# A change to a kernel

A Trainium2 kernel in Tile for eight cores. Each change is traced through the code before it is run; then its result is given, and at the end why.

## The inputs

From the reference program:

~~~python
kernel_name = 'mk_xattn_ffn_d1_seqx_r4_c909bc'
~~~

The reference program's inputs, by name, type and shape, before any split over the cores:

~~~text
x: bfloat16 [8, 256, 512]
ctx_2048: bfloat16 [8, 256, 512]
L0_xattn_Wq: bfloat16 [256, 256]
L0_xattn_bq: bfloat16 [256]
L0_xattn_Wk: bfloat16 [256, 256]
L0_xattn_bk: bfloat16 [256]
L0_xattn_Wv: bfloat16 [256, 256]
L0_xattn_bv: bfloat16 [256]
L0_xattn_Wo: bfloat16 [256, 256]
L0_xattn_bo: bfloat16 [256]
L0_ffn_rms_weight: bfloat16 [512]
L0_ffn_router_w: bfloat16 [512, 8]
L0_ffn_w_gate: bfloat16 [8, 512, 256]
L0_ffn_w_up: bfloat16 [8, 512, 256]
L0_ffn_w_down: bfloat16 [8, 256, 512]
L0_ffn_sw_gate: bfloat16 [512, 256]
L0_ffn_sw_up: bfloat16 [512, 256]
L0_ffn_sw_down: bfloat16 [256, 512]
~~~

## The kernel

This version passes the check below.

~~~python
import contextlib
import concourse.bass as bass
from concourse import mybir
from concourse.masks import make_identity
from concourse.replica_groups import get_hbm_peer
F32 = mybir.dt.float32
BF = mybir.dt.bfloat16
ACT = mybir.ActivationFunctionType
ALU = mybir.AluOpType
PAIR = ("core_a", "core_b")
C, T, E, F = 256, 512, 8, 256
EN = mybir.EngineType
ORDERED = {EN.PE, EN.Activation, EN.DVE, EN.SP, EN.Pool}
SHIFT = 64.0
CHANNEL = 35.75
QMAX, KSUM = 7.0, 80.0
RC_MAX = 1e29
CAP = 64
GROUPS = [list(range(8))]
def input_shard_spec():
    spec = {"x": (PAIR, None, None), "ctx_2048": (PAIR, None, None)}
    for n in ("Wq", "Wk", "Wv", "Wo"):
        spec["L0_xattn_" + n] = ("hbm", None)
    for n in ("bq", "bk", "bv", "bo"):
        spec["L0_xattn_" + n] = ("hbm",)
    return spec
def kernel(tc, ins, outs):
    nc = tc.nc
    out = outs[0]
    with tc.sbuf_pool(name="sb", bufs=1) as sb, tc.psum_pool(name="ps", bufs=1) as ps, tc.manual_schedule(engines=ORDERED):
        tiles = {}
        def sbt(shape, dt, name):
            if name not in tiles:
                tiles[name] = sb.tile(shape, dt, name=name)
            return tiles[name]
        def bank(name, tag="mm", dt=F32, shape=(128, T)):
            return ps.tile(list(shape), dt, name=name, tag=tag, bufs={"s": 3, "av": 1, "mm": 1}[tag])
        stack = contextlib.ExitStack()
        x_sb = [sbt([128, 2, T], BF, f"x_sb{b}") for b in range(2)]
        c_sb = [sbt([128, 2, T], BF, f"c_sb{b}") for b in range(2)]
        xo = sbt([128, 2, T], BF, "xo")
        wn = {k: sbt([128, C], BF, "wn_" + k) for k in "qkvo"}
        brow = sbt([2, C], BF, "brow")
        brow2 = sbt([2, T], BF, "brow2")
        warm = sbt([128, T], BF, "warm")
        nc.vector.memset(warm[:], 0.0)
        nc.vector.memset(brow[:], 0.0)
        ones = sbt([128, 1], BF, "ones")
        nc.gpsimd.memset(ones[:], 1.0)
        nc.vector.memset(brow2[:], 0.0)
        by_head = sbt([128, 128], BF, "by_head")
        nc.vector.memset(by_head[:], 0.0)
        for h in range(4):
            nc.vector.memset(by_head[32 * h : 32 * h + 32, 32 * h : 32 * h + 32], 1.0)
        pm = sbt([128, 2, 2], F32, "pm")
        for j, v in enumerate((1.0 / CHANNEL, -1.0 / CHANNEL, 1e-20, -1e-20)):
            nc.vector.memset(pm[:, j // 2, j % 2 : j % 2 + 1], v)
        def rows(ap):
            return ap.rearrange("(a p) t -> p a t", p=128)
        def load_w(eng, k):
            return eng.dma_start(out=wn[k][:], in_=ins["L0_xattn_W" + k][:, :])
        def row1(n):
            return ins[n][:].rearrange("(o c) -> o c", o=1)
        def behind(d, prior):
            tc.add_manual_dep(d.ins, prior.ins.name, mybir.DependencyInfo(mybir.DependencyClass.Sync, mybir.DependencyReason.DATA), reason="bulk loads behind urgent ones")
        for ct in range(2):
            nc.sync.dma_start(out=x_sb[0][:, ct], in_=ins["x"][0, ct * 128 : ct * 128 + 128, :])
        load_w(nc.sync, "k")
        nc.sync.dma_start(out=c_sb[0][:], in_=rows(ins["ctx_2048"][0]))
        load_w(nc.sync, "q")
        load_w(nc.sync, "v")
        ident = sbt([128, 128], BF, "ident")
        for j, n in enumerate(("L0_xattn_bq", "L0_xattn_bk")):
            nc.gpsimd.dma_start(
                out=brow[j : j + 1, 0:C].rearrange("o (h k) -> o h k", k=32)[:, :, 0:16],
                in_=ins[n][:].rearrange("(o h k) -> o h k", o=1, k=16),
            )
        make_identity(nc, ident[:])
        mhalf = sbt([128, 2], F32, "mhalf")
        nc.gpsimd.memset(mhalf[:], -0.5)
        nc.sync.dma_start(out=x_sb[1][:], in_=rows(ins["x"][1]))
        nc.sync.dma_start(out=c_sb[1][:], in_=rows(ins["ctx_2048"][1]))
        load_w(nc.sync, "o")
        rw = sbt([128, 4, E], BF, "rw")
        wg = sbt([128, 9, 4, F], BF, "wg")
        wu = sbt([128, 9, 4, F], BF, "wu")
        wd = sbt([128, 9, 2, T], BF, "wd")
        nc.sync.dma_start(out=wg[:, 8], in_=rows(ins["L0_ffn_sw_gate"][:, :]))
        nc.sync.dma_start(out=wu[:, 8], in_=rows(ins["L0_ffn_sw_up"][:, :]))
        member = nc.sync.partition_id() % 2
        for b in range(2):
            nc.sync.dma_start(out=xo[:, b], in_=ins["x"][b, bass.ds(member * 128, 128), :])
        nc.sync.dma_start(out=rw[:], in_=rows(ins["L0_ffn_router_w"][:, :]))
        for e0 in range(0, 8, 2):
            for n, t in (("L0_ffn_w_gate", wg), ("L0_ffn_w_up", wu)):
                nc.sync.dma_start(out=t[:, e0 : e0 + 2], in_=ins[n][e0 : e0 + 2].rearrange("e (a p) f -> p e a f", p=128))
        def load_down(prior):
            behind(nc.sync.dma_start(out=wd[:, 8], in_=rows(ins["L0_ffn_sw_down"][:, :])), prior)
            for e0 in range(0, 8, 2):
                nc.sync.dma_start(out=wd[:, e0 : e0 + 2], in_=ins["L0_ffn_w_down"][e0 : e0 + 2].rearrange("e (a p) f -> p e a f", p=128))
        bqk = sbt([128, 2, 2], F32, "bqk")
        bvo = sbt([128, 2], F32, "bvo")
        rmsw = sbt([128, 4], F32, "rmsw")
        v_sb = [sbt([128, 4, 8, 17], BF, f"v_sb{b}") for b in range(2)]
        upto = sbt([128, 128], BF, "upto")
        slots = sbt([128, E, CAP], BF, "slots")
        wcomb = [sbt([128, 128], BF, f"wcomb{b}") for b in range(2)]
        sel = sbt([128, 8, 128], BF, "sel")
        wqT = sbt([128, 2, 2, 4, 32], BF, "wqT")
        wkT = sbt([128, 2, 2, 4, 32], BF, "wkT")
        wvT = sbt([128, 2, 128], BF, "wvT")
        woT = sbt([128, 2, 128], BF, "woT")
        nc.vector.memset(wkT[:, :, :, :, 16:32], 0.0)
        nc.vector.memset(wqT[:, :, :, :, 16:32], 0.0)
        def transpose_w(name, dst, padded, eng, tag):
            pt = bank("wt_ps", tag, BF, (128, 2, 128))
            for ct in range(2):
                nc.tensor.transpose(pt[:, ct], wn[name][:, ct * 128 : ct * 128 + 128], ident[:])
            if padded:
                o = dst[:, :, :, :, 0:16].rearrange("p a g h k -> p a (g h) k")
                i = pt[:].rearrange("p a (gh k) -> p a gh k", k=16)
            else:
                o, i = dst[:], pt[:]
            if eng == "act":
                nc.scalar.copy(out=o, in_=i)
            else:
                nc.vector.tensor_copy(out=o, in_=i)
        xn = x_sb
        ln = {}
        def ln1_stats(b, cts=(0, 1)):
            st = sbt([128, 2, 6], F32, f"st1_{b}")
            mv = sbt([128, 2, 2], F32, f"mv1_{b}")
            ve = sbt([128, 2], F32, f"ve1_{b}")
            r = sbt([128, 2], F32, f"r1_{b}")
            for ct in cts:
                nc.vector.bn_stats(out=st[:, ct], in_=x_sb[b][:, ct])
                nc.vector.bn_aggr(out=mv[:, ct], in_=st[:, ct])
                nc.gpsimd.tensor_scalar(out=ve[:, ct : ct + 1], in0=mv[:, ct, 1:2], scalar1=1e-5, scalar2=None, op0=ALU.add)
                nc.gpsimd.tensor_tensor(out=r[:, ct : ct + 1], in0=ve[:, ct : ct + 1], in1=mhalf[:, 0:1], op=ALU.pow)
            ln[b] = mv, r
        def ln1_apply(b):
            mv, r = ln[b]
            for ct in range(2):
                nc.vector.tensor_scalar(out=xn[b][:, ct], in0=x_sb[b][:, ct], scalar1=mv[:, ct, 0:1], scalar2=r[:, ct : ct + 1], op0=ALU.subtract, op1=ALU.mult)
        qT = [sbt([128, 2, T], BF, f"qT{b}") for b in range(2)]
        kT = [sbt([128, 2, T], BF, f"kT{b}") for b in range(2)]
        pq = {}
        def proj_qk(b, g, j, eng, tag, pre=0):
            src, w = ((xn, wqT), (c_sb, wkT))[j]
            p = pq[b, g, j] = bank("qk_ps", tag)
            for _ in range(pre):
                nc.tensor.matmul(p[:], lhsT=warm[:, 0:128], rhs=warm[:], start=True, stop=True)
            for ct in range(2):
                nc.tensor.matmul(p[:], lhsT=w[:, ct, g].rearrange("p h k -> p (h k)"), rhs=src[b][:, ct], start=ct == 0, stop=ct == 1)
            if eng:
                evac_qk(b, g, j, eng)
        def first_qk(j):
            src, w = ((xn, wqT), (c_sb, wkT))[j]
            p = pq["first", j] = [bank("qk2_ps", tg) for tg in (("s", "s"), ("s", "mm"))[j]]
            for ct in range(2):
                for hf in ((1, 0), (0, 1))[j]:
                    nc.tensor.matmul(p[hf][:, 0:C], lhsT=w[:, ct, 0].rearrange("p h k -> p (h k)"), rhs=src[0][:, ct, hf * C : hf * C + C], start=ct == 0, stop=ct == 1)
        qc = [sbt([128, 2, T], BF, f"qc{b}") for b in range(2)]
        q0 = sbt([128, T], BF, "q0")
        k0 = sbt([128, 128], BF, "k0")
        ka = sbt([128, 128], BF, "ka")
        kmx = sbt([128, 4], F32, "kmx")
        qmx = sbt([128, 4], F32, "qmx")
        k0mx = sbt([128, 1], F32, "k0mx")
        X = mybir.AxisListType.X
        def largest(out_ap, in_ap):
            nc.vector.tensor_reduce(out=out_ap, in_=in_ap, axis=X, op=ALU.max, apply_absolute_value=True)
        def limits(b, g):
            i = 2 * b + g
            largest(kmx[:, i : i + 1], kT[b][:, g])
            lim = sbt([128, 2], F32, f"lim{i}")
            nc.vector.scalar_tensor_tensor(out=lim[:], in0=pm[:, 0], scalar=kmx[:, i : i + 1], in1=pm[:, 1], op0=ALU.mult, op1=ALU.add)
            nc.vector.reciprocal(lim[:], lim[:])
        def hold(b, g):
            lim = sbt([128, 2], F32, f"lim{2 * b + g}")
            nc.vector.tensor_scalar(out=qc[b][:, g], in0=qT[b][:, g], scalar1=lim[:, 0:1], scalar2=lim[:, 1:2], op0=ALU.min, op1=ALU.max)
        def first_k():
            p, bias = pq["first", 1], bqk[:, 1, 0:1]
            nc.scalar.activation(ka[:], p[0][:, 0:128], ACT.Abs, bias=bias)
            nc.scalar.activation(kT[0][:, 0, 0:128], p[0][:, 0:128], ACT.Identity, bias=bias)
        def first_q():
            p, dst, bias = pq["first", 0], qT[0], bqk[:, 0, 0:1]
            bs = bank("bs_ps", "av", F32, (128, 128))
            nc.tensor.matmul(bs[:], lhsT=by_head[:], rhs=ka[:], start=True, stop=True)
            nc.scalar.activation(dst[:, 0, 0:C], p[0][:, 0:C], ACT.Identity, bias=bias)
            nc.vector.tensor_scalar(out=dst[:, 0, C:T], in0=p[1][:, 0:C], scalar1=bias, scalar2=None, op0=ALU.add)
            nc.vector.scalar_tensor_tensor(out=k0[:], in0=bs[:], scalar=KSUM, in1=kT[0][:, 0, 0:128], op0=ALU.is_le, op1=ALU.mult)
            nc.vector.tensor_scalar(out=q0[:], in0=dst[:, 0], scalar1=QMAX, scalar2=-QMAX, op0=ALU.min, op1=ALU.max)
            p, bias = pq["first", 1], bqk[:, 1, 0:1]
            nc.scalar.activation(kT[0][:, 0, 128:C], p[0][:, 128:C], ACT.Identity, bias=bias)
            nc.scalar.activation(kT[0][:, 0, C:T], p[1][:, 0:C], ACT.Identity, bias=bias)
            nc.vector.tensor_reduce(out=k0mx[:], in_=bs[:], axis=X, op=ALU.max)
        def evac_qk(b, g, j, eng):
            p, dst = pq[b, g, j], (qT, kT)[j]
            bias = bqk[:, j, g : g + 1]
            cut = {"act": T, "dve": 0, "both": 264}[eng]
            if cut:
                nc.scalar.activation(dst[b][:, g, 0:cut], p[:, 0:cut], ACT.Identity, bias=bias)
            if cut < T:
                nc.vector.tensor_scalar(out=dst[b][:, g, cut:], in0=p[:, cut:], scalar1=bias, scalar2=None, op0=ALU.add)
        def proj_v(b, tag):
            p = bank("v_ps", tag, F32, (128, 4, 128))
            for st in range(4):
                for ct in range(2):
                    nc.tensor.matmul(p[:, st], lhsT=c_sb[b][:, ct, st * 128 : st * 128 + 128], rhs=wvT[:, ct], start=st == 0 and ct == 0, stop=ct == 1, skip_group_check=True)
            nc.vector.tensor_copy(out=v_sb[b][:, :, :, 0:16], in_=p[:].rearrange("p s (h k) -> p s h k", k=16))
        o_sb = [sbt([128, 4, 8, 16], BF, f"o_sb{b}") for b in range(2)]
        p_sb, a_ps, sc = {}, {}, {}
        rcs = sbt([128, 64 + 6 + 16], F32, "rcs")
        def scores(n):
            b, g, st = n // 8, n // 4 % 2, n % 4
            if st == 0:
                p_sb[b, g] = sb.tile([128, 4, 4, T], BF, name="p_sb", tag="p_sb", bufs=2)
            s2 = [bank("s_ps", "s", F32, (128, 2, T)) for _ in range(2)]
            for h in range(4):
                nc.tensor.matmul(
                    s2[h // 2][:, h % 2],
                    lhsT=(kT[b][32 * h : 32 * h + 32, g, st * 128 : st * 128 + 128] if n else k0[32 * h : 32 * h + 32]),
                    rhs=(qc[b][32 * h : 32 * h + 32, g] if n else q0[32 * h : 32 * h + 32]),
                    start=True,
                    stop=True,
                )
            sc[n] = s2
        def exps(n, units=(0, 1)):
            b, g, st = n // 8, n // 4 % 2, n % 4
            s2 = sc[n]
            for i in units:
                nc.scalar.activation(p_sb[b, g][:, st, 2 * i : 2 * i + 2], s2[i][:], ACT.Exp, bias=-SHIFT, scale=0.25)
        def av(n):
            b, g, st = n // 8, n // 4 % 2, n % 4
            if st == 0:
                a_ps[b, g] = bank("av_ps", "av", F32, (128, 4, 4, 17))
            a = a_ps[b, g]
            for h in range(4):
                for tt in range(4):
                    nc.tensor.matmul(
                        a[:, tt, h],
                        lhsT=p_sb[b, g][:, st, h, tt * 128 : tt * 128 + 128],
                        rhs=v_sb[b][:, st, 4 * g + h],
                        start=st == 0 and h == 0 and tt == 0,
                        stop=st == 3,
                        skip_group_check=True,
                    )
        def o_evac(b, g):
            a = a_ps[b, g]
            i = 16 * (2 * b + g)
            rc = rcs[:, i : i + 16].rearrange("p (a b c) -> p a b c", a=4, c=1)
            nc.vector.tensor_scalar(out=rc, in0=a[:, :, :, 16:17], scalar1=1e-37, scalar2=None, op0=ALU.max)
            nc.vector.reciprocal(rc, rc)
            nc.vector.tensor_tensor(out=o_sb[b][:, :, 4 * g : 4 * g + 4], in0=a[:, :, :, 0:16], in1=rc.to_broadcast([128, 4, 4, 16]), op=ALU.mult)
        oT = [sbt([128, T], BF, f"oT{b}") for b in range(2)]
        peer = [sbt([128, T], BF, f"peer{b}") for b in range(2)]
        gath = {n: sbt([128, 8, w], BF, "g_" + n) for n, w in (("a", T + 2), ("b0", C), ("b1", C))}
        links = {}
        def gather(dst, src, slot):
            cc = links["cc"]
            recv = cc.sems[slot]
            cc.remote_dma_broadcast_einops(dst[:], src[:], remote_sem=recv, repeat="R p f -> S p R f")
            cc.wait_inc(recv, 16, acquire=[dst[:]])
        def swap(dst, src, slot):
            cc = links["cc"]
            recv = cc.sems[slot]
            for arm in tc.SwitchCoreId([EN.Pool]):
                to = get_hbm_peer(arm.pa)
                cc.remote_dma(dst[:], src[:], remote_sem=recv, pid=to.peer_pid, routing_id=to.peer_routing_id, dma_engine_mask=to.peer_dma_mask)
            cc.wait_inc(recv, 16, acquire=[dst[:]])
        x1 = [sbt([128, T], F32, f"x1_{b}") for b in range(2)]
        hT = [sbt([128, 4, 128], BF, f"hT{b}") for b in range(2)]
        wbc = []
        def exchange(b, tag, again=False):
            pt = bank("ot_ps", tag, BF, (128, 4, 128))
            for tt in range(4):
                nc.tensor.transpose(pt[:, tt], o_sb[b][:, tt].rearrange("p h k -> p (h k)"), ident[:])
            nc.vector.tensor_scalar(out=oT[b][:], in0=pt[:].rearrange("p a b -> p (a b)"), scalar1=bvo[:, 0:1], scalar2=None, op0=ALU.add)
            if again:
                gather(links["orc"][:, b], oT[b], b)
            else:
                swap(peer[b], oT[b], b)
        zs, rt, wTs = {}, {}, {}
        def mid_y(b, tag, base=None):
            p = bank("y_ps", tag)
            for j in range(2):
                if base is not None:
                    w, o = woT[:, j], links["orc"][:, b, bass.ds(base + j, 1)].rearrange("p o t -> p (o t)")
                else:
                    w, o = woT[:, bass.ds((mine, other)[j], 1)].rearrange("p o t -> p (o t)"), (oT, peer)[j][b][:]
                nc.tensor.matmul(p[:], lhsT=w, rhs=o, start=j == 0, stop=j == 1)
            ev = nc.vector.scalar_tensor_tensor(out=x1[b][:], in0=p[:], scalar=bvo[:, 1:2], in1=xo[:, b], op0=ALU.add, op1=ALU.add)
            return ev
        def mid_bn(b):
            st = sbt([128, 6], F32, f"st2_{b}")
            mv = sbt([128, 2], F32, f"mv2_{b}")
            nc.vector.bn_stats(out=st[:], in_=x1[b][:])
            nc.vector.bn_aggr(out=mv[:], in_=st[:])
            rb = sbt([128, 1], F32, f"rb_{b}")
            ve = sbt([128, 1], F32, f"ve_{b}")
            nc.gpsimd.tensor_scalar(out=ve[:], in0=mv[:, 1:2], scalar1=1.0 + 1e-6, scalar2=1e-11, op0=ALU.mult, op1=ALU.add)
            nc.gpsimd.tensor_tensor(out=rb[:], in0=ve[:], in1=mhalf[:, 0:1], op=ALU.pow)
            zs[b] = mv, rb
        def mid_z(b):
            mv, rb = zs[b]
            z = sbt([128, T], BF, f"z{b}")
            nc.vector.tensor_scalar(out=z[:], in0=x1[b][:], scalar1=mv[:, 0:1], scalar2=rb[:], op0=ALU.subtract, op1=ALU.mult)
            zs[b] = z
        def mid_h(b, tag):
            z = zs[b]
            pt = bank("ht_ps", tag, BF, (128, 4, 128))
            for dt in range(4):
                nc.tensor.transpose(pt[:, dt], z[:, dt * 128 : dt * 128 + 128], ident[:])
            nc.vector.tensor_tensor(out=hT[b][:], in0=pt[:], in1=rmsw[:].unsqueeze(2).to_broadcast([128, 4, 128]), op=ALU.mult)
        def mid_router(b, tag, late=False):
            lp = bank("lg_ps", tag, F32, (128, E))
            for dt in range(4):
                nc.tensor.matmul(lp[:], lhsT=hT[b][:, dt], rhs=rw[:, dt], start=dt == 0, stop=dt == 3)
            lg = sbt([128, E], F32, f"lg{b}")
            m8 = sbt([128, 8], F32, f"m8{b}")
            nm = sbt([128, 1], F32, f"nm{b}")
            pe = sbt([128, E], F32, f"pe{b}")
            pm = sbt([128, E], F32, f"pm{b}")
            den = sbt([128, 1], F32, f"den{b}")
            nc.vector.tensor_copy(out=lg[:], in_=lp[:])
            nc.vector.max(out=m8[:], in_=lg[:])
            nc.vector.tensor_scalar(out=nm[:], in0=m8[:, 0:1], scalar1=-1.0, scalar2=None, op0=ALU.mult)
            msk = sbt([128, E], BF, f"msk{b}")
            nc.vector.tensor_scalar(out=msk[:], in0=lg[:], scalar1=m8[:, 1:2], scalar2=None, op0=ALU.is_ge)
            rt[b] = lg, m8, pe, pm, den
            if not late:
                mid_router1(b, nm)
            return nm
        def mid_router1(b, nm):
            lg, m8, pe, pm, den = rt[b]
            nc.scalar.activation(pe[:], lg[:], ACT.Exp, bias=nm[:])
        def mid_router2(b):
            lg, m8, pe, pm, den = rt[b]
            nc.vector.scalar_tensor_tensor(out=pm[:], in0=lg[:], scalar=m8[:, 1:2], in1=pe[:], op0=ALU.is_ge, op1=ALU.mult, accum_out=den[:])
            nc.vector.reciprocal(den[:], den[:])
            nc.vector.tensor_scalar(out=wcomb[b][:, 0:E], in0=pm[:], scalar1=den[:], scalar2=0.5, op0=ALU.mult, op1=ALU.mult)
        def mid_w(b, tag):
            wt = bank("wct_ps", tag, BF, (128, 128))
            wT = sbt([128, 128], BF, f"wT{b}")
            nc.tensor.transpose(wt[:], wcomb[b][:], ident[:])
            nc.vector.tensor_copy(out=wT[:], in_=wt[:])
            wTs[b] = wT
        def mid_bc(b, tag):
            wT = wTs[b]
            for e, tg in ((0, tag), (4, "s")):
                p = bank("wb_ps", tg, F32, (128, 4, 128))
                for j in range(4):
                    nc.tensor.matmul(p[:, j], lhsT=sel[:, e + j], rhs=wT[:], start=j == 0, stop=True, skip_group_check=True)
                nc.scalar.copy(out=wbc[b][:, e : e + 4], in_=p[:])
        aT = []
        order = [8, 0, 1, 2, 3, 4, 5, 6, 7]
        def gu_mm(b, es, tag, part=(0, 4), p=None):
            if p is None:
                p = bank("gu_ps", tag, F32, (128, len(es), 4, 128))
            for j, e in enumerate(es):
                for i in range(*part):
                    w = (wg, wu)[i // 2]
                    ft = i % 2
                    for dt in range(4):
                        nc.tensor.matmul(p[:, j, i], lhsT=w[:, e, dt, ft * 128 : ft * 128 + 128], rhs=hT[b][:, dt], start=dt == 0 and i == 0, stop=dt == 3, skip_group_check=True)
            return b, es, p
        def evac_gu(job):
            b, es, p = job
            gv = sb.tile([128, 1, 4, 128], BF, name="gv", tag="gv", bufs=2)
            nc.vector.tensor_copy(out=gv[:], in_=p[:])
            return b, es, gv
        def act(job):
            b, es, p = job[:3]
            k = len(es)
            g = p[:, :, 0:2]
            th = sb.tile([128, 2, 2, 128], BF, name="th", tag="th", bufs=4)[:, 0:k]
            nc.scalar.activation(th, g, ACT.Tanh, scale=0.5)
            gs = g
            if k == 2:
                gs = sb.tile([128, 2, 2, 128], BF, name="gs", tag="gs", bufs=4)[:]
                nc.scalar.copy(out=gs, in_=g)
            return (*job, th, gs)
        def d1(job):
            b, es, p, th, gs = job
            k = len(es)
            t1 = sb.tile([128, k, 2, 128], BF if k == 2 else F32, name="t1", tag="t1%d" % k, bufs=3)[:]
            nc.vector.scalar_tensor_tensor(out=t1, in0=th, scalar=1.0, in1=p[:, :, 2:4], op0=ALU.add, op1=ALU.mult)
            return b, es, gs, t1
        def d2(job, a8=None):
            b, es, gs, t1 = job
            k = len(es)
            if es == [8]:
                nc.vector.scalar_tensor_tensor(out=aT[b][:, 8:9] if a8 is None else a8[b][:], in0=t1, scalar=0.5, in1=gs, op0=ALU.mult, op1=ALU.mult)
                return None
            t2 = sb.tile([128, 2, 2, 128], BF, name="t2", tag="t2", bufs=3)[:, 0:k]
            nc.vector.tensor_tensor(out=t2, in0=t1, in1=gs, op=ALU.mult)
            return b, es, t2
        def d3(job):
            b, es, t2 = job
            k, e0 = len(es), es[0]
            nc.vector.tensor_tensor(out=aT[b][:, e0 : e0 + k], in0=t2, in1=wbc[b][:, e0 : e0 + k].unsqueeze(2).to_broadcast([128, k, 2, 128]), op=ALU.mult)
        ht = [sbt([128, 4, E * CAP], BF, f"ht{b}") for b in range(2)]
        ae = [sbt([128, E, 2, CAP], BF, f"ae{b}") for b in range(2)]
        a8 = [sbt([128, 1, 2, 128], BF, f"a8{b}") for b in range(2)]
        pick = [sbt([128, E, CAP], BF, f"pick{b}") for b in range(2)]
        back = [sbt([128, 4, 128], BF, f"back{b}") for b in range(2)]
        ysb = [sbt([128, 4, T], BF, f"ysb{b}") for b in range(2)]
        def route(b, tag):
            msk = sbt([128, E], BF, f"msk{b}")
            pos = sbt([128, E], F32, f"pos{b}")
            pp = bank("pos_ps", tag, F32, (128, E))
            nc.tensor.matmul(pp[:], lhsT=upto[:], rhs=msk[:], start=True, stop=True)
            nc.vector.tensor_tensor(out=pos[:], in0=pp[:], in1=msk[:], op=ALU.mult)
            nc.vector.tensor_tensor(out=pick[b][:], in0=slots[:], in1=pos[:].unsqueeze(2).to_broadcast([128, E, CAP]), op=ALU.is_equal)
        def crowded(b):
            pos = sbt([128, E], F32, f"pos{b}")
            nc.vector.tensor_scalar(out=rcs[:, 70 + 8 * b : 78 + 8 * b], in0=pos[:], scalar1=RC_MAX / (CAP + 1), scalar2=None, op0=ALU.mult)
        def dispatch_mm(b, half, tag):
            p = bank("dp_ps", tag, F32, (128, 2, E * CAP))
            for j in range(2):
                dt = 2 * half + j
                nc.tensor.matmul(p[:, j], lhsT=zs[b][:, dt * 128 : dt * 128 + 128], rhs=pick[b][:].rearrange("p e s -> p (e s)"), start=True, stop=True)
            return p
        def dispatch_evac(b, half, p, engs):
            for j in range(2):
                dt = 2 * half + j
                if engs[j] == "act":
                    nc.scalar.activation(ht[b][:, dt], p[:, j], ACT.Copy, scale=rmsw[:, dt : dt + 1])
                else:
                    nc.vector.tensor_scalar(out=ht[b][:, dt], in0=p[:, j], scalar1=rmsw[:, dt : dt + 1], scalar2=None, op0=ALU.mult)
        def gs_mm(b, e0, tag="s", k=4):
            p = bank("gs_ps", tag, F32, (128, k, 4, CAP))
            for j in range(k):
                e = e0 + j
                for i in range(4):
                    w = (wg, wu)[i // 2]
                    ft = i % 2
                    for dt in range(4):
                        nc.tensor.matmul(p[:, j, i], lhsT=w[:, e, dt, ft * 128 : ft * 128 + 128], rhs=ht[b][:, dt, e * CAP : e * CAP + CAP], start=j % 2 == 0 and i == 0 and dt == 0, stop=dt == 3, skip_group_check=True)
            return p
        def gs_act(b, e0, p, k=4):
            th = sb.tile([128, 4, 2, CAP], BF, name="th", tag="th", bufs=4)[:, 0:k]
            gs = sb.tile([128, 4, 2, CAP], BF, name="gs", tag="gs", bufs=4)[:, 0:k]
            nc.scalar.activation(th, p[:, :, 0:2], ACT.Tanh, scale=0.5)
            nc.scalar.copy(out=gs, in_=p[:, :, 0:2])
            return th, gs
        def gs_dve(b, e0, p, tg, k=4):
            th, gs = tg
            t1 = sb.tile([128, 4, 2, CAP], BF, name="t1", tag="t12", bufs=3)[:, 0:k]
            nc.vector.scalar_tensor_tensor(out=t1, in0=th, scalar=1.0, in1=p[:, :, 2:4], op0=ALU.add, op1=ALU.mult)
            nc.vector.tensor_tensor(out=ae[b][:, e0 : e0 + k], in0=t1, in1=gs, op=ALU.mult)
        def back_p(b):
            pw = sb.tile([128, E, CAP], BF, name="pw", tag="pw", bufs=1)
            nc.vector.tensor_tensor(out=pw[:], in0=pick[b][:], in1=wcomb[b][:, 0:E].unsqueeze(2).to_broadcast([128, E, CAP]), op=ALU.mult)
            return pw
        def back_t(b, pw, tag):
            pt = bank("bk_ps", tag, BF, (128, 4, 128))
            for i in range(4):
                nc.tensor.transpose(pt[:, i], pw[:, 2 * i : 2 * i + 2].rearrange("p e s -> p (e s)"), ident[:])
            nc.vector.tensor_copy(out=back[b][:], in_=pt[:])
        def down_mm(b, i, tag="s"):
            p = bank("yy_ps", tag, F32, (128, 2, T))
            for j in range(2):
                for ft in range(2):
                    for m in range(2):
                        e = 2 * (i + j) + m
                        nc.tensor.matmul(p[CAP * m : CAP * m + CAP, j], lhsT=ae[b][:, e, ft], rhs=wd[:, e, ft], start=ft == 0, stop=ft == 1, skip_group_check=True)
            return p
        def down_evac(b, i, p, engs):
            for j in range(2):
                if engs[j] == "act":
                    nc.scalar.copy(out=ysb[b][:, i + j], in_=p[:, j])
                else:
                    nc.vector.tensor_copy(out=ysb[b][:, i + j], in_=p[:, j])
        def combine(b, cs, tag, name, parts):
            w = cs.stop - cs.start
            if 8 in parts:
                dn_ps[name] = bank("dn_ps", tag, F32, (128, w))
            dn = dn_ps[name]
            for i in parts:
                if i == 8:
                    for ft in range(2):
                        nc.tensor.matmul(dn[:], lhsT=a8[b][:, 0, ft], rhs=wd[:, 8, ft, cs], start=ft == 0, stop=False)
                else:
                    nc.tensor.matmul(dn[:], lhsT=back[b][:, i], rhs=ysb[b][:, i, cs], start=False, stop=i == 3)
            if 3 in parts:
                finish(b, cs, name, dn)
        def finish(b, cs, name, dn):
            w = cs.stop - cs.start
            o = sbt(list(gath[name].shape[::2]), BF, "o_" + name)
            nc.vector.tensor_tensor(out=o[:, 0:w], in0=dn[:], in1=x1[b][:, cs], op=ALU.add)
            send(b, gath[name], o, cs, {"a": 2, "b0": 3, "b1": 4}[name])
        def send(b, dst, src, cols, slot):
            gather(dst, src, slot)
            o = out.rearrange("(i b) (m p) t -> b m p i t", b=2, p=128)
            for m in range(2):
                nc.sync.dma_start(out=o[b, m][:, :, cols], in_=dst[:, :, 0 : cols.stop - cols.start].rearrange("p (i m) t -> p i m t", m=2)[:, :, m, :])
        dn_ps = {}
        def down(b, cs, tag, name, es=order):
            w = cs.stop - cs.start
            if es[0] == order[0]:
                dn_ps[name] = bank("dn_ps", tag, F32, (128, w))
            dn = dn_ps[name]
            for e in es:
                for ft in range(2):
                    nc.tensor.matmul(dn[:], lhsT=aT[b][:, e, ft], rhs=wd[:, e, ft, cs], start=e == order[0] and ft == 0, stop=e == order[-1] and ft == 1)
            if es[-1] == order[-1]:
                finish(b, cs, name, dn)
        def busy(k, tag):
            p = bank("busy_ps", tag)
            for _ in range(k):
                nc.tensor.matmul(p[:], lhsT=warm[:, 0:128], rhs=warm[:], start=True, stop=True)
        mine = nc.tensor.snap(nc.tensor.partition_id() % 2)
        other = nc.tensor.snap(1 - mine)
        busy(4, "av")
        transpose_w("k", wkT, True, "act", "mm")
        ln1_stats(0)
        busy(1, "av")
        pt = bank("b_ps", "mm", BF, (128, 2, 2))
        for i in range(2):
            nc.tensor.transpose(pt[:, i], brow[:, i * 128 : i * 128 + 128], ident[0:2, 0:2])
        nc.vector.tensor_copy(out=bqk[:], in_=pt[:].rearrange("p g j -> p j g"))
        transpose_w("q", wqT, True, "act", "s")
        first_qk(1)
        ln1_apply(0)
        first_k()
        first_qk(0)
        first_q()
        for b in range(2):
            nc.gpsimd.memset(v_sb[b][:, :, :, 16:17], 1.0)
            nc.gpsimd.memset(wcomb[b][:], 0.0)
        nc.gpsimd.dma_start(out=brow2[0:1, 0:128], in_=row1("L0_xattn_bv"))
        nc.gpsimd.dma_start(out=brow2[0:1, 128:C], in_=row1("L0_xattn_bo"))
        nc.gpsimd.dma_start(out=brow2[1:2, :], in_=row1("L0_ffn_rms_weight"))
        nc.gpsimd.memset(upto[:], 1.0)
        nc.gpsimd.affine_select(out=upto[:], in_=upto[:], pattern=[[1, 128]], base=0, channel_multiplier=-1, compare_op=ALU.is_ge, fill=0.0)
        nc.gpsimd.iota(slots[:], pattern=[[0, E], [1, CAP]], base=1, channel_multiplier=0, allow_small_or_imprecise_dtypes=True)
        nc.gpsimd.memset(sel[:], 1.0)
        nc.gpsimd.affine_select(out=sel[:], in_=sel[:], pattern=[[-1, 8], [0, 128]], base=0, channel_multiplier=1, compare_op=ALU.is_equal, fill=0.0)
        def biases2(tag):
            pt = bank("b_ps", tag, BF, (128, 264))
            for ct in range(2):
                nc.tensor.transpose(pt[:, ct * 128 : ct * 128 + 128], wn["o"][:, ct * 128 : ct * 128 + 128], ident[:])
            for i in range(4):
                nc.tensor.transpose(pt[:, 256 + 2 * i : 258 + 2 * i], brow2[:, i * 128 : i * 128 + 128], ident[0:2, 0:2])
            b = pt[:, 256:264].rearrange("p (i j) -> p i j", j=2)
            nc.vector.tensor_copy(out=woT[:], in_=pt[:, 0:256].rearrange("p (a c) -> p a c", a=2))
            nc.vector.tensor_copy(out=bvo[:], in_=b[:, 0:2, 0])
            nc.vector.tensor_copy(out=rmsw[:], in_=b[:, :, 1])
        def fill(n):
            if n == 0:
                limits(0, 0)
                hold(0, 0)
                transpose_w("v", wvT, False, "dve", "av")
                proj_qk(0, 1, 1, "dve", "mm")
            if n == 1:
                proj_v(0, "av")
                limits(0, 1)
            if n == 2:
                proj_qk(0, 1, 0, "dve", "mm", 1)
                hold(0, 1)
                ln1_stats(1, (0,))
            if n in (3, 4, 5):
                g, j = {3: (0, 1), 4: (1, 1), 5: (0, 0)}[n]
                proj_qk(1, g, j, "dve", "mm", n < 5)
            if n == 3:
                ln1_stats(1, (1,))
            if n == 4:
                ln1_apply(1)
            if n == 5:
                limits(1, 0)
            if n == 6:
                hold(1, 0)
                proj_v(1, "mm")
            if n == 7:
                proj_qk(1, 1, 0, "dve", "mm")
            if n in (8, 12):
                if n == 12:
                    busy(1, "mm")
                    mid_h(0, "mm")
                av(n - 1)
                o_evac((n - 1) // 8, (n - 1) // 4 % 2)
            if n == 8:
                biases2("mm")
            if n == 9:
                exchange(0, "av")
                limits(1, 1)
                hold(1, 1)
                busy(3, "mm")
            if n == 10:
                load_down(mid_y(0, "mm"))
                mid_bn(0)
                largest_q(0)
            if n == 11:
                mid_z(0)
                largest_q(1)
                busy(2, "mm")
            if n == 13:
                G[8] = evac_gu(gu_mm(0, [8], "mm"))
            if n == 14:
                G["nm"] = mid_router(0, "mm", True)
                largest_q(2)
            if n == 15:
                route(0, "mm")
        def largest_q(i):
            largest(qmx[:, i : i + 1], qT[i // 2][:, i % 2])
            if i == 0:
                nc.vector.tensor_scalar(out=rcs[:, 64:65], in0=qmx[:, 0:1], scalar1=RC_MAX / QMAX, scalar2=None, op0=ALU.mult)
                nc.vector.tensor_scalar(out=rcs[:, 65:66], in0=k0mx[:], scalar1=RC_MAX / KSUM, scalar2=None, op0=ALU.mult)
            if i == 3:
                nc.vector.scalar_tensor_tensor(out=rcs[:, 66:70], in0=kmx[:], scalar=RC_MAX / CHANNEL, in1=qmx[:], op0=ALU.mult, op1=ALU.mult)
        def unsafe_flag():
            m = sbt([128, 1], F32, "flag")
            nc.vector.tensor_reduce(out=m[:], in_=rcs[:], axis=X, op=ALU.max)
            oa = sbt([128, T + 2], BF, "o_a")
            nc.vector.tensor_scalar(out=oa[:, T : T + 2], in0=m[:].to_broadcast([128, 2]), scalar1=0.99 * RC_MAX, scalar2=None, op0=ALU.is_gt)
        def any_unsafe():
            fr = sbt([128, 1], BF, "fl_r")
            fi = sbt([1, 1], mybir.dt.int32, "fl_i")
            nc.vector.tensor_reduce(out=fr[:], in_=gath["a"][:, :, T], axis=mybir.AxisListType.X, op=ALU.max)
            p = bank("fl_ps", "mm", F32, (1, 1))
            nc.tensor.matmul(p[:], lhsT=fr[:], rhs=ones[:], start=True, stop=True)
            nc.vector.tensor_copy(out=fi[:], in_=p[:])
            return nc.values_load(fi[0:1, 0:1], min_val=0, max_val=256)
        def safe_attention(b):
            for g in range(2):
                for h in range(4):
                    for tt in range(4):
                        s = bank("f_s", "s")
                        nc.tensor.matmul(s[:], lhsT=qT[b][32 * h : 32 * h + 32, g, tt * 128 : tt * 128 + 128], rhs=kT[b][32 * h : 32 * h + 32, g], start=True, stop=True)
                        nm = sb.tile([128, 1], F32, name="f_nm", tag="f_nm", bufs=2)
                        nc.vector.tensor_reduce(out=nm[:], in_=s[:], axis=mybir.AxisListType.X, op=ALU.max)
                        nc.vector.tensor_scalar(out=nm[:], in0=nm[:], scalar1=-0.25, scalar2=None, op0=ALU.mult)
                        pr = sb.tile([128, T], BF, name="f_pr", tag="f_pr", bufs=2)
                        nc.scalar.activation(pr[:], s[:], ACT.Exp, bias=nm[:], scale=0.25)
                        pt = bank("f_pt", "s", BF, (128, 4, 128))
                        for st in range(4):
                            nc.tensor.transpose(pt[:, st], pr[:, st * 128 : st * 128 + 128], ident[:])
                        pT = sb.tile([128, 4, 128], BF, name="f_pT", tag="f_pT", bufs=2)
                        nc.vector.tensor_copy(out=pT[:], in_=pt[:])
                        a = bank("f_a", "av", F32, (128, 17))
                        for st in range(4):
                            nc.tensor.matmul(a[:], lhsT=pT[:, st], rhs=v_sb[b][:, st, 4 * g + h], start=st == 0, stop=st == 3)
                        rc = sb.tile([128, 1], F32, name="f_rc", tag="f_rc", bufs=2)
                        nc.vector.reciprocal(rc[:], a[:, 16:17])
                        nc.vector.tensor_scalar(out=o_sb[b][:, tt, 4 * g + h], in0=a[:, 0:16], scalar1=rc[:], scalar2=None, op0=ALU.mult)
        def again():
            spare = [sb.tile([128, 4, 4, T], BF, name="p_sb", tag="p_sb", bufs=2)[:].rearrange("p a b t -> p (a b t)") for _ in range(2)]
            links["orc"] = spare[0].rearrange("p (b r t) -> p b r t", b=2, r=8)
            aT[:] = [spare[1][:, 0:2304].rearrange("p (e f t) -> p e f t", e=9, f=2)] * 2
            wbc[:] = [spare[1][:, 2304:3328].rearrange("p (e t) -> p e t", e=8)] * 2
            with tc.collective(replica_groups=GROUPS, shared_outs=[links["orc"], *(t[:] for t in gath.values())], sems=5) as cc:
                links["cc"] = cc
                for b in range(2):
                    safe_attention(b)
                    exchange(b, "mm", True)
                    mid_y(b, "mm", nc.tensor.snap((nc.tensor.partition_id() // 2) * 2))
                    mid_bn(b)
                    mid_z(b)
                    mid_h(b, "mm")
                    mid_router(b, "mm")
                    mid_router2(b)
                    mid_w(b, "mm")
                    mid_bc(b, "mm")
                    d2(d1(act(gu_mm(b, [8], "s"))))
                    for e in range(0, 8, 2):
                        d3(d2(d1(act(gu_mm(b, [e, e + 1], "s")))))
                    if b == 0:
                        down(0, slice(0, T), "av", "a")
                    else:
                        down(1, slice(0, C), "av", "b0")
                        down(1, slice(C, T), "mm", "b1")
        G = {}
        links["cc"] = stack.enter_context(tc.collective(replica_groups=GROUPS, shared_outs=[t[:] for t in (*peer, *gath.values())], sems=5))
        for n in range(16):
            if n % 4 == 3:
                av(n - 2)
            scores(n)
            if n > 1 and n % 4 in (0, 2):
                av(n - 2)
            exps(n)
            fill(n)
            if n == 4:
                av(n - 1)
                o_evac(0, 0)
        av(14)
        D = [dispatch_mm(0, 0, "s"), None]
        mid_router1(0, G["nm"])
        dispatch_evac(0, 0, D[0], ("act", "act"))
        av(15)
        D[1] = dispatch_mm(0, 1, "s")
        o_evac(1, 1)
        dispatch_evac(0, 1, D[1], ("act", "dve"))
        exchange(1, "av")
        mid_router2(0)
        G[8] = act(G[8])
        pw = back_p(0)
        P0 = gs_mm(0, 0)
        t0 = gs_act(0, 0, P0)
        back_t(0, pw, "mm")
        d2(d1(G[8]), a8)
        P1 = gs_mm(0, 4)
        t1 = gs_act(0, 4, P1)
        gs_dve(0, 0, P0, t0)
        mid_y(1, "mm")
        mid_bn(1)
        gs_dve(0, 4, P1, t1)
        Y0 = down_mm(0, 0)
        mid_z(1)
        mid_h(1, "mm")
        down_evac(0, 0, Y0, ("act", "act"))
        Y1 = down_mm(0, 2)
        down_evac(0, 2, Y1, ("act", "act"))
        mid_router(1, "mm")
        G[8] = gu_mm(1, [8], "s")
        route(1, "mm")
        mid_router2(1)
        D = [dispatch_mm(1, 0, "s"), dispatch_mm(1, 1, "s")]
        G[8] = act(G[8])
        dispatch_evac(1, 0, D[0], ("act", "dve"))
        dispatch_evac(1, 1, D[1], ("act", "dve"))
        largest_q(3)
        crowded(0)
        crowded(1)
        unsafe_flag()
        combine(0, slice(0, T), "av", "a", [8, 0, 1, 2, 3])
        P0 = gs_mm(1, 0)
        t0 = gs_act(1, 0, P0)
        d2(d1(G[8]), a8)
        pw = back_p(1)
        back_t(1, pw, "mm")
        gs_dve(1, 0, P0, t0)
        P1 = gs_mm(1, 4)
        t1 = gs_act(1, 4, P1)
        gs_dve(1, 4, P1, t1)
        Y0 = down_mm(1, 0)
        down_evac(1, 0, Y0, ("act", "dve"))
        combine(1, slice(0, C), "av", "b0", [8])
        combine(1, slice(C, T), "mm", "b1", [8])
        Y1 = down_mm(1, 2)
        combine(1, slice(0, C), "av", "b0", [0, 1])
        combine(1, slice(C, T), "mm", "b1", [0, 1])
        down_evac(1, 2, Y1, ("act", "dve"))
        combine(1, slice(0, C), "av", "b0", [2, 3])
        combine(1, slice(C, T), "mm", "b1", [2, 3])
        stack.close()
        with tc.If(any_unsafe() > 0):
            again()
~~~

## The check

Each version is built for the chip and then run in the instruction-level simulator with its race detector on. The run must end, and the outputs must be finite and agree with the reference within bounds. A version can fail by a data race, a semaphore race, a deadlock, NaN or inf, wrong values, a read of memory that it has not written, or a refusal by the build. The simulator fills memory that was never written with NaN and refuses most reads of bytes that still belong to an earlier tile. Tile gives a tile its slot at its first write; tiles of one tag take their slots in the order in which the code first writes them, while other ready work may be reordered; a deadlock over slots is found when the kernel is built. The race detector takes semaphore waits and drains, with what follows from them, as order. Queue order serves between TensorE's matmuls and transposes, except in the row-tile case below; on another engine it does not order a compute instruction's write after an earlier compute instruction's read, whatever the distance. It also counts as data races, when nothing orders them, two engines on one PSUM bank and 32-partition quadrant, reads included; two matmuls from different row tiles of one tiling mode into one bank and quadrant; and two Pool instructions in which different Q7 cores both read or both write the same 16 partitions, the cores being counted from each operand's start partition. A wait on an engine's compute instruction covers its earlier compute instructions. Most reads of SBUF or PSUM bytes last written under another tensor's name are refused, padding included.

## Change 1, to the kernel above

~~~diff
--- before.py
+++ after.py
@@ -416,22 +416,19 @@
         def crowded(b):
             pos = sbt([128, E], F32, f"pos{b}")
             nc.vector.tensor_scalar(out=rcs[:, 70 + 8 * b : 78 + 8 * b], in0=pos[:], scalar1=RC_MAX / (CAP + 1), scalar2=None, op0=ALU.mult)
-        def dispatch_mm(b, half, tag):
-            p = bank("dp_ps", tag, F32, (128, 2, E * CAP))
-            for j in range(2):
-                dt = 2 * half + j
+        def dispatch(b, dts, tag, engs):
+            p = bank("dp_ps", tag, F32, (128, len(dts), E * CAP))
+            for j, dt in enumerate(dts):
                 nc.tensor.matmul(p[:, j], lhsT=zs[b][:, dt * 128 : dt * 128 + 128], rhs=pick[b][:].rearrange("p e s -> p (e s)"), start=True, stop=True)
-            return p
-        def dispatch_evac(b, half, p, engs):
-            for j in range(2):
-                dt = 2 * half + j
+            for j, dt in enumerate(dts):
                 if engs[j] == "act":
                     nc.scalar.activation(ht[b][:, dt], p[:, j], ACT.Copy, scale=rmsw[:, dt : dt + 1])
                 else:
                     nc.vector.tensor_scalar(out=ht[b][:, dt], in0=p[:, j], scalar1=rmsw[:, dt : dt + 1], scalar2=None, op0=ALU.mult)
-        def gs_mm(b, e0, tag="s", k=4):
-            p = bank("gs_ps", tag, F32, (128, k, 4, CAP))
-            for j in range(k):
+        def gs_mm(b, e0, js=(0, 4), p=None):
+            if p is None:
+                p = bank("gs_ps", "s", F32, (128, 4, 4, CAP))
+            for j in range(*js):
                 e = e0 + j
                 for i in range(4):
                     w = (wg, wu)[i // 2]
@@ -439,17 +436,19 @@
                     for dt in range(4):
                         nc.tensor.matmul(p[:, j, i], lhsT=w[:, e, dt, ft * 128 : ft * 128 + 128], rhs=ht[b][:, dt, e * CAP : e * CAP + CAP], start=j % 2 == 0 and i == 0 and dt == 0, stop=dt == 3, skip_group_check=True)
             return p
-        def gs_act(b, e0, p, k=4):
+        def gs_act(p, js=(0, 4)):
+            k = js[1] - js[0]
             th = sb.tile([128, 4, 2, CAP], BF, name="th", tag="th", bufs=4)[:, 0:k]
             gs = sb.tile([128, 4, 2, CAP], BF, name="gs", tag="gs", bufs=4)[:, 0:k]
-            nc.scalar.activation(th, p[:, :, 0:2], ACT.Tanh, scale=0.5)
-            nc.scalar.copy(out=gs, in_=p[:, :, 0:2])
+            nc.scalar.activation(th, p[:, js[0] : js[1], 0:2], ACT.Tanh, scale=0.5)
+            nc.scalar.copy(out=gs, in_=p[:, js[0] : js[1], 0:2])
             return th, gs
-        def gs_dve(b, e0, p, tg, k=4):
+        def gs_dve(b, e0, p, tg, js=(0, 4)):
             th, gs = tg
+            k = js[1] - js[0]
             t1 = sb.tile([128, 4, 2, CAP], BF, name="t1", tag="t12", bufs=3)[:, 0:k]
-            nc.vector.scalar_tensor_tensor(out=t1, in0=th, scalar=1.0, in1=p[:, :, 2:4], op0=ALU.add, op1=ALU.mult)
-            nc.vector.tensor_tensor(out=ae[b][:, e0 : e0 + k], in0=t1, in1=gs, op=ALU.mult)
+            nc.vector.scalar_tensor_tensor(out=t1, in0=th, scalar=1.0, in1=p[:, js[0] : js[1], 2:4], op0=ALU.add, op1=ALU.mult)
+            nc.vector.tensor_tensor(out=ae[b][:, e0 + js[0] : e0 + js[1]], in0=t1, in1=gs, op=ALU.mult)
         def back_p(b):
             pw = sb.tile([128, E, CAP], BF, name="pw", tag="pw", bufs=1)
             nc.vector.tensor_tensor(out=pw[:], in0=pick[b][:], in1=wcomb[b][:, 0:E].unsqueeze(2).to_broadcast([128, E, CAP]), op=ALU.mult)
@@ -459,20 +458,20 @@
             for i in range(4):
                 nc.tensor.transpose(pt[:, i], pw[:, 2 * i : 2 * i + 2].rearrange("p e s -> p (e s)"), ident[:])
             nc.vector.tensor_copy(out=back[b][:], in_=pt[:])
-        def down_mm(b, i, tag="s"):
-            p = bank("yy_ps", tag, F32, (128, 2, T))
-            for j in range(2):
+        def down_mm(b, i, js=(0, 2), p=None):
+            if p is None:
+                p = bank("yy_ps", "s", F32, (128, 2, T))
+            for j in range(*js):
                 for ft in range(2):
                     for m in range(2):
                         e = 2 * (i + j) + m
                         nc.tensor.matmul(p[CAP * m : CAP * m + CAP, j], lhsT=ae[b][:, e, ft], rhs=wd[:, e, ft], start=ft == 0, stop=ft == 1, skip_group_check=True)
             return p
-        def down_evac(b, i, p, engs):
-            for j in range(2):
-                if engs[j] == "act":
-                    nc.scalar.copy(out=ysb[b][:, i + j], in_=p[:, j])
-                else:
-                    nc.vector.tensor_copy(out=ysb[b][:, i + j], in_=p[:, j])
+        def down_evac(b, i, j, p, eng):
+            if eng == "act":
+                nc.scalar.copy(out=ysb[b][:, i + j], in_=p[:, j])
+            else:
+                nc.vector.tensor_copy(out=ysb[b][:, i + j], in_=p[:, j])
         def combine(b, cs, tag, name, parts):
             w = cs.stop - cs.start
             if 8 in parts:
@@ -597,12 +596,15 @@
                 largest_q(1)
                 busy(2, "mm")
             if n == 13:
-                G[8] = evac_gu(gu_mm(0, [8], "mm"))
+                G["nm"] = mid_router(0, "mm", True)
+                G[8] = gu_mm(0, [8], "mm", (0, 2))
+                route(0, "av")
+                G[8] = evac_gu(gu_mm(0, [8], "mm", (2, 4), G[8][2]))
             if n == 14:
-                G["nm"] = mid_router(0, "mm", True)
-                largest_q(2)
+                dispatch(0, (0,), "mm", ("dve",))
             if n == 15:
-                route(0, "mm")
+                dispatch(0, (1,), "mm", ("dve",))
+                dispatch(0, (2, 3), "s", ("dve", "act"))
         def largest_q(i):
             largest(qmx[:, i : i + 1], qT[i // 2][:, i % 2])
             if i == 0:
@@ -685,63 +687,71 @@
                 av(n - 1)
                 o_evac(0, 0)
         av(14)
-        D = [dispatch_mm(0, 0, "s"), None]
         mid_router1(0, G["nm"])
-        dispatch_evac(0, 0, D[0], ("act", "act"))
         av(15)
-        D[1] = dispatch_mm(0, 1, "s")
         o_evac(1, 1)
-        dispatch_evac(0, 1, D[1], ("act", "dve"))
+        P0 = gs_mm(0, 0, (0, 2))
+        G[8] = act(G[8])
         exchange(1, "av")
         mid_router2(0)
-        G[8] = act(G[8])
+        gs_mm(0, 0, (2, 4), P0)
         pw = back_p(0)
-        P0 = gs_mm(0, 0)
-        t0 = gs_act(0, 0, P0)
+        t0 = gs_act(P0)
+        d2(d1(G[8]), a8)
+        P1 = gs_mm(0, 4, (0, 2))
+        gs_dve(0, 0, P0, t0)
         back_t(0, pw, "mm")
-        d2(d1(G[8]), a8)
-        P1 = gs_mm(0, 4)
-        t1 = gs_act(0, 4, P1)
-        gs_dve(0, 0, P0, t0)
         mid_y(1, "mm")
         mid_bn(1)
-        gs_dve(0, 4, P1, t1)
+        gs_mm(0, 4, (2, 4), P1)
+        t1 = gs_act(P1)
+        combine(0, slice(0, T), "av", "a", [8])
         Y0 = down_mm(0, 0)
         mid_z(1)
+        down_evac(0, 0, 0, Y0, "act")
+        down_evac(0, 0, 1, Y0, "act")
         mid_h(1, "mm")
-        down_evac(0, 0, Y0, ("act", "act"))
+        mid_router(1, "mm")
+        gs_dve(0, 4, P1, t1)
         Y1 = down_mm(0, 2)
-        down_evac(0, 2, Y1, ("act", "act"))
-        mid_router(1, "mm")
+        down_evac(0, 2, 0, Y1, "act")
+        down_evac(0, 2, 1, Y1, "act")
+        route(1, "mm")
+        combine(0, slice(0, T), "av", "a", [0, 1])
         G[8] = gu_mm(1, [8], "s")
-        route(1, "mm")
-        mid_router2(1)
-        D = [dispatch_mm(1, 0, "s"), dispatch_mm(1, 1, "s")]
-        G[8] = act(G[8])
-        dispatch_evac(1, 0, D[0], ("act", "dve"))
-        dispatch_evac(1, 1, D[1], ("act", "dve"))
+        dispatch(1, (0, 1), "s", ("act", "dve"))
+        dispatch(1, (2, 3), "s", ("act", "dve"))
+        largest_q(2)
         largest_q(3)
         crowded(0)
         crowded(1)
         unsafe_flag()
-        combine(0, slice(0, T), "av", "a", [8, 0, 1, 2, 3])
-        P0 = gs_mm(1, 0)
-        t0 = gs_act(1, 0, P0)
-        d2(d1(G[8]), a8)
+        combine(0, slice(0, T), "av", "a", [2, 3])
+        G[8] = act(G[8])
+        mid_router2(1)
         pw = back_p(1)
         back_t(1, pw, "mm")
+        P0 = gs_mm(1, 0)
+        t0 = gs_act(P0)
+        d2(d1(G[8]), a8)
+        P1 = gs_mm(1, 4, (0, 2))
         gs_dve(1, 0, P0, t0)
-        P1 = gs_mm(1, 4)
-        t1 = gs_act(1, 4, P1)
-        gs_dve(1, 4, P1, t1)
+        t1 = gs_act(P1, (0, 2))
+        gs_mm(1, 4, (2, 4), P1)
         Y0 = down_mm(1, 0)
-        down_evac(1, 0, Y0, ("act", "dve"))
+        t2 = gs_act(P1, (2, 4))
+        gs_dve(1, 4, P1, t1, (0, 2))
         combine(1, slice(0, C), "av", "b0", [8])
         combine(1, slice(C, T), "mm", "b1", [8])
-        Y1 = down_mm(1, 2)
+        Y1 = down_mm(1, 2, (0, 1))
+        down_evac(1, 0, 0, Y0, "act")
+        gs_dve(1, 4, P1, t2, (2, 4))
+        down_evac(1, 0, 1, Y0, "dve")
+        down_mm(1, 2, (1, 2), Y1)
+        down_evac(1, 2, 0, Y1, "act")
         combine(1, slice(0, C), "av", "b0", [0, 1])
         combine(1, slice(C, T), "mm", "b1", [0, 1])
-        down_evac(1, 2, Y1, ("act", "dve"))
+        down_evac(1, 2, 1, Y1, "dve")
         combine(1, slice(0, C), "av", "b0", [2, 3])
         combine(1, slice(C, T), "mm", "b1", [2, 3])
         stack.close()
~~~

### Trace

1. The diff, hunk by hunk.
 - `dispatch(b, dts, tag, engs)` joins matmul and evacuation. Its PSUM tile is `(128, len(dts), 512)` F32, one or two banks, written into `ht[b][:, dt]`.
 - `gs_mm`, `gs_act` and `gs_dve` gain a range `js` over the four experts of a tile; `gs_mm` may continue an old `p`. Tags `s`, `th`, `gs`, `t12`.
 - `down_mm` gains `js` and `p`; `down_evac` takes one `j`. `down_evac` touches `ysb[b][:, i + j]`.
 - `fill` 13 to 15: router, half of the shared expert, `route(0, "av")`, the other half, then dispatches on `mm`, `mm` and `s`.
 - The tail is reordered: halves interleaved, `combine(0, ...)` cut into [8], [0,1], [2,3], `largest_q(2)` moved down, `mid_router2(1)` moved down.

2. PSUM space. `s` has 3 slots of 2 banks, `av` 1, `mm` 1, which makes 8. A one-element `dispatch` is 512*4 = 2048 B, one bank, so it fits `mm`; the two-element one is 4096 B and goes to `s`. Each matmul writes `p[:, j]`, one bank exactly.

3. Does `route(0, "av")` at n=13 collide with attention sums in the single `av` bank? At n=12, `av(10)` runs, then fill 12 runs `av(11)` and `o_evac(0..)` for (1,0). At n=13, `n % 4 == 1`, so the loop issues no `av`. `pos_ps` follows the read of `a_ps[1,0]`. At n=14 `av(12)` has st=0 and allocates `a_ps[1,1]`; it waits for DVE's `pos` product, which depends only on the `pos` matmul, earlier on PE. From n=14 to `o_evac(1,1)` no other `av` tile appears. No cycle and no overlap.

4. Fill 13 on `mm`: `lg_ps` is released by `tensor_copy(out=lg[:], ...)`, then `gu_ps` is taken. The first half has `start=dt == 0 and i == 0`; the second, parts 2 and 3, never starts. The Trainium skill on PSUM states that a start clears the bits of the whole 2 KiB bank and that a non-starting matmul overwrites where the bit is clear. Columns 256 to 511 were cleared by part 0, so dt=0 overwrites and dt=1..3 add. The start in between belongs to `pos_ps` in the `av` bank, so it leaves these bits alone. `G[8][2]` is `p` of the returned `(b, es, p)`. Then `evac_gu` copies all four parts.

5. Inputs of the earlier route and dispatch. `msk0` is written in `mid_router(0, "mm", True)`, before `route`; `upto` and `slots` come from Pool before the loop. `pick[0]` is written at n=13 and read at n=14. `zs[0]` is the tensor `z0` since `mid_z(0)` at n=11; `rmsw` comes from `biases2` at n=8. All four `ht[0]` columns are written: dt 0 and 1 by DVE, 2 by DVE, 3 by ScalarE. Every reader, from `gs_mm(0, 0, (0, 2))` on, comes later.

6. `mm` at n=14 and 15: the first dispatch waits for the `gv` copy, the second for DVE's evacuation of the first. The dispatch on `s` at n=15 needs one of three slots held by `scores(14)` and `scores(15)`; both `exps` are already ahead on ScalarE and need nothing that PE issues later.

7. `s` slots in the tail. P0 takes one; P1 a second; `gs_dve(0, 0)` releases P0; Y0 takes a slot beside P1. Y0 reads experts 2*(0+j)+m = 0..3, written by `gs_dve(0, 0)`. `gs_dve(0, 4)` precedes Y1, which reads 4..7. Then G[8] of batch 1, and two dispatches: G[8], D0, D1 fill three slots, so D1 may need Y1's slot. Y1's evacuations are on ScalarE behind Y0's and the batch 1 router's Exp, whose inputs come from matmuls that PE issued before Y1. That closes.

8. Batch 1: P0 takes a slot from a dispatch; P1 makes G[8], P0, P1 live, three. Y0 needs a fourth allocation: `d2(d1(G[8]), a8)` stands on DVE before, and its inputs are `act(G[8])` and old PSUM, so G[8] is freed; `gs_dve(1, 0, P0, t0)` also needs only PE work already issued. Y1 then finds P0's slot or G[8]'s. There is no wait on later PE work.

9. Split tiles and banks. `gs_mm`'s tile has 4*64*4 = 1024 B per expert, so j=0,1 fill bank 0 and j=2,3 bank 1. Start falls on `j % 2 == 0`, thus on j=0 and j=2, once per bank. `gs_act(P1, (0, 2))` reads bank 0 only, written before; the second half writes bank 1. For batch 0, `gs_act(P0)` follows both halves. `down_mm` has one bank per j, and evacuating j=0 while j=1 is written touches different banks. Whichever accesses do share a bank are ordered by the framework's dependency tracking.

10. Do the halves name the right experts? `ae[b][:, e0 + js[0] : e0 + js[1]]` gives 4..5 for t1 and 6..7 for t2. Y1's j=0 reads 4,5 after the first, j=1 reads 6,7 after the second. `ysb[1]` 2 and 3 are evacuated before `[2, 3]`; 0 and 1 before `[0, 1]`. `th`/`gs` half tiles are written and read on `0:k` with k=2, so no unwritten part is read. Their four buffers cover G[8], t0, t1, t2; `t12` has three for short-lived values.

11. `combine(0, ..., [8])` takes `av` after `exchange(1, "av")`'s `ot_ps` is read; `a8[0]` was written by `d2` above. `[0, 1]` needs `back[0]` and `ysb[0]` 0,1, and `[2, 3]` needs 2,3; all are written earlier. No other `av` tile comes before `finish`, so the open group keeps its bank, and the only start there is its own. `finish` sends `o_a` whole; `unsafe_flag()` writes columns T and T+1 before it.

12. The flag: `largest_q(2)` precedes `largest_q(3)`, which reads all four `qmx` columns. `crowded(0)` and `crowded(1)` follow both routes, so `rcs` 70..85 are written; 64, 65 come from n=10. `qT[1]` is not overwritten.

13. Remaining order. `mid_router2(0)` follows `mid_router1(0)` and precedes `back_p(0)`; `mid_router2(1)` precedes `back_p(1)`. `act(G[8])` for batch 0 reads `gv`. Pool's sequence of swaps, `mid_bn` and gathers is unchanged, as are receive slots 0..4. `again()` calls only functions whose signatures still fit. New operands: DVE and ScalarE read PSUM and write SBUF, with at most one PSUM tensor input in each DVE op.

14. Weighing. No fault followed from the lines. The riskiest access is `pos_ps` in the `av` bank amid attention, closed by `o_evac` of (1,0) in fill 12 and by `av(12)` being the next writer only at n=14. The residual doubt is a slot cycle; steps 6 to 8 find every release ahead of the instruction that waits for it. The forecast is a pass.

Verdict before the run: it passes the check (chance of passing: 85 in 100).

### Result

The version passed the check.

## Why change 1 passed

A near version read memory that it had not written, or went out of bounds:

~~~text
concourse.bass_interp.WorkerFailure: Worker process crashed during simulation: 5 (exit code 1), 6 (exit code 1), 7 (exit code 1)
Worker 5 raised RuntimeError: Attempt to read data for sbuf tensor qmx_193 (id: 51) accessed memory that's partially uninitialized
(The other workers' errors are in this exception's `raised`, and on stderr.)
~~~

From that version to this one:

~~~diff
--- before.py
+++ after.py
@@ -722,4 +722,5 @@
         dispatch(1, (0, 1), "s", ("act", "dve"))
         dispatch(1, (2, 3), "s", ("act", "dve"))
+        largest_q(2)
         largest_q(3)
         crowded(0)
~~~

`qmx` is a `[128, 4]` tile filled one column at a time by `largest(qmx[:, i : i + 1], ...)`. When `i == 3`, `largest_q` reads all of it: `in0=kmx[:]`, `in1=qmx[:]`, into `rcs[:, 66:70]`. Columns 0 and 1 are written in `fill(10)` and `fill(11)`, and column 3 by `largest_q(3)` itself. Column 2 has only `largest_q(2)`.

The kernel before the change called it at `n == 14`. The change gives that branch to `dispatch(0, (0,), "mm", ("dve",))`, so the call must reappear ahead of `largest_q(3)`. It does, in the tail just before it. `qT[1]` is complete by then and nothing rewrites it, so the later read yields the same maximum.

The near version differs by this one line. Its message says a read of `qmx_193` touched memory "partially uninitialized", which fits one missing column of four. The message names no instruction. The only other read of the tile, `in0=qmx[:, 0:1]`, takes a column that the line before it writes, so the reader is the `scalar_tensor_tensor` with `in1=qmx[:]`.

The deciding rule is the check's: the simulator refuses a VectorE instruction's read of SBUF bytes never written. That the four calls cover all four columns comes from the code.

On a chip. No chip run of this version is shown, and a pass in the simulator leaves that open.

The trace in hindsight. Step 12 decided it: `largest_q(2)` precedes `largest_q(3)`, "which reads all four `qmx` columns". The near run, which lacks the call altogether, bears out that column 2 needs its write; that the write must come before the read follows from the code. Step 14 ranked another access, `pos_ps` in the `av` bank, as riskiest; the near run shows nothing about that one.

One slip: step 3 writes "`o_evac(0..)` for (1,0)". At `n == 12` the call is `o_evac((n - 1) // 8, (n - 1) // 4 % 2)`, so `o_evac(1, 0)`; its conclusion stands. The other recounted numbers hold: 8 banks, 1024 B per expert, experts 4 to 7 for Y1, `rcs` columns 70 to 85.

The pass settles the doubt left open on a slot cycle: the version built and ran to the end.

To carry over. When calls that each fill one column of a tile are moved between phases of a reordered kernel, list every column's writer and check that all of them precede the first read of the whole tile.
